# Moving the first residual add from VectorE to GpSimd, and rescheduling the layer-norm steps of the attention input and the first residual

A Trainium2 kernel in raw Bass, reviewed for correctness before it was run.

## The reference

~~~python
import numpy as np
import jax
import jax.numpy as jnp
def _softmax(x, axis=-1):
    return jax.nn.softmax(x, axis=axis)
def _gelu(x):
    return jax.nn.gelu(x, approximate=True)
def _silu(x):
    return jax.nn.silu(x)
def _sigmoid(x):
    return jax.nn.sigmoid(x)
def _layernorm(x, axis=-1, eps=1e-05):
    m = jnp.mean(x, axis=axis, keepdims=True)
    v = jnp.var(x, axis=axis, keepdims=True)
    return (x - m) / jnp.sqrt(v + eps)
def _scatter_add(tgt, idx, src, axis=0):
    return tgt.at[idx].add(src)
def _segment_sum(src, seg, n):
    return jax.ops.segment_sum(src, seg, n)
kernel_name = 'mk_perceiver_d1_seqx_r4_191c13'
def setup_inputs(seed: int=0):
    np.random.seed(seed)
    _w = jnp.asarray
    def _rec_inputs():
        import jax
        import jax.numpy as jnp
        _rk = jax.random.key(seed)
        x = -0.0003929 + 0.9999 * jax.random.normal(jax.random.fold_in(_rk, 1), (128, 32, 1024), jnp.float32)
        _lenS = 32 - jax.random.randint(jax.random.fold_in(_rk, 7), (128,), 0, max(1, 32 // 4) + 1, jnp.int32)
        _lenS2 = 257 - jax.random.randint(jax.random.fold_in(_rk, 8), (128,), 0, max(1, 257 // 4) + 1, jnp.int32)
        _ctx_1024P = jax.random.normal(jax.random.fold_in(_rk, 11), (128, 16, 256), jnp.float32)
        _ctx_1024c = jax.random.dirichlet(jax.random.fold_in(_rk, 511), 0.3 * jnp.ones((16,), jnp.float32), (128, 257))
        _ctx_1024t = jnp.einsum('bsk,bkd->bsd', _ctx_1024c, _ctx_1024P)
        _ctx_1024t = _ctx_1024t * jax.lax.rsqrt(jnp.mean(jnp.square(_ctx_1024t)) + 1e-12) * 0.953939
        ctx_1024 = -1.39393e-06 + 0.999914 * (_ctx_1024t + 0.3 * jax.random.normal(jax.random.fold_in(_rk, 611), (128, 257, 256), jnp.float32))
        _validS = jnp.arange(32)[None, :] < _lenS[:, None]
        _validS2 = jnp.arange(257)[None, :] < _lenS2[:, None]
        _causal = jnp.tril(jnp.ones((32, 32), dtype=bool))
        mask_SxS2_ff0 = jnp.where(jnp.ones((32, 257), dtype=bool), 0.0, -1000000000.0).astype(jnp.float32)
        return (x, ctx_1024, mask_SxS2_ff0)
    x, ctx_1024, mask_SxS2_ff0 = _rec_inputs()
    def _L0_xattn_setup():
        import math
        import jax, jax.numpy as jnp
        import numpy as np
        N_HEADS = 32
        N_KV_HEADS = 8
        N_REP = N_HEADS // N_KV_HEADS
        HEAD_DIM = 1024 // N_HEADS
        key = jax.random.key(seed)
        kq, kk, kv = jax.random.split(key, 3)
        B, S, T = (2, 512, 512)
        q = jax.random.normal(kq, (B, S, N_HEADS * HEAD_DIM), dtype=jnp.float32)
        k = jax.random.normal(kk, (B, T, N_KV_HEADS * HEAD_DIM), dtype=jnp.float32)
        v = jax.random.normal(kv, (B, T, N_KV_HEADS * HEAD_DIM), dtype=jnp.float32)
        mask = jnp.zeros((S, T), dtype=jnp.float32)
        return {'q': q, 'k': k, 'v': v, 'start_pos': 0, 'mask': mask}
    _L0_xattn_all = _L0_xattn_setup()
    _L0_xattn_in = {k: v for k, v in _L0_xattn_all.items() if k in ()}
    del _L0_xattn_all
    def _L0_attn_setup():
        import jax, jax.numpy as jnp
        import numpy as np
        N_STATE = 64
        SEQ_L = 1024
        BATCH, HCH = (16, 128)
        DT_MIN, DT_MAX = (0.001, 0.1)
        def _make_DPLR_HiPPO(N):
            P = np.sqrt(1 + 2 * np.arange(N))
            A = P[:, None] * P[None, :]
            A = np.tril(A) - np.diag(np.arange(N))
            nhippo = -A
            p = 0.5 * np.sqrt(2 * np.arange(1, N + 1) + 1.0)
            q = 2 * p
            S = nhippo + p[:, None] * q[None, :]
            Lambda, V = np.linalg.eig(S)
            Vc = V.conj().T
            p_t = Vc @ p
            q_t = Vc @ q.conj()
            return (Lambda, p_t, q_t, Vc)
        def _ri(z):
            return np.stack([z.real, z.imag], axis=-1).astype(np.float32)
        def _cplx(x_ri):
            return x_ri[..., 0] + 1j * x_ri[..., 1]
        def _s4_kernel(Lambda, p, q, B, Ct, step, L):
            Omega = jnp.exp(-2j * jnp.pi * (jnp.arange(L) / L))
            g = 2.0 / step * ((1.0 - Omega) / (1.0 + Omega))
            c = 2.0 / (1.0 + Omega)
            denom = g[:, None] - Lambda[None, :]
            cauchy = lambda v: (v[None, :] / denom).sum(-1)
            k00 = cauchy(Ct.conj() * B)
            k01 = cauchy(Ct.conj() * p)
            k10 = cauchy(q.conj() * B)
            k11 = cauchy(q.conj() * p)
            at_roots = c * (k00 - k01 * (1.0 / (1.0 + k11)) * k10)
            return jnp.fft.ifft(at_roots, L).real
        key = jax.random.key(seed)
        k_u, k_ct, k_b, k_d, k_ls = jax.random.split(key, 5)
        Lambda, p, q, Vc = _make_DPLR_HiPPO(N_STATE)
        u = jax.random.normal(k_u, (BATCH, HCH, SEQ_L), dtype=jnp.float32)
        Ct_ri = jax.random.normal(k_ct, (1, N_STATE, 2), dtype=jnp.float32) / np.sqrt(N_STATE)
        Bp = jax.random.normal(k_b, (N_STATE, 1), dtype=jnp.float32) / np.sqrt(N_STATE)
        D = jax.random.uniform(k_d, (1,), dtype=jnp.float32)
        log_step = jax.random.uniform(k_ls, (1,), dtype=jnp.float32, minval=np.log(DT_MIN), maxval=np.log(DT_MAX))
        return {'u': u, 'Lambda_ri': jnp.asarray(_ri(Lambda)), 'p_ri': jnp.asarray(_ri(p)), 'q_ri': jnp.asarray(_ri(q)), 'Vc_ri': jnp.asarray(_ri(Vc)), 'Ct_ri': Ct_ri, 'Bp': Bp, 'D': D, 'log_step': log_step}
    _L0_attn_all = _L0_attn_setup()
    _L0_attn_in = {k: v for k, v in _L0_attn_all.items() if k in ('Lambda_ri', 'p_ri', 'q_ri', 'Vc_ri', 'Ct_ri', 'Bp', 'D', 'log_step')}
    del _L0_attn_all
    def _L0_ffn_setup():
        import jax, jax.numpy as jnp
        import numpy as np
        IN_F = 1024
        OUT_F = 1024
        RANK = 8
        NUM_EXPERTS = 64
        TOP_K = 16
        ROUTER_DIM = 16
        ALPHA = 32
        SCALING = ALPHA / TOP_K
        BOTTLENECK = NUM_EXPERTS * RANK
        key = jax.random.key(seed)
        ks = jax.random.split(key, 5)
        x = jax.random.normal(ks[0], (4, 1024, IN_F), dtype=jnp.float32)
        bound_a = float(np.sqrt(6.0 / IN_F))
        A_w = jax.random.uniform(ks[1], (BOTTLENECK, IN_F), jnp.float32, -bound_a, bound_a)
        B_w = jax.random.normal(ks[2], (OUT_F, BOTTLENECK), dtype=jnp.float32) * 0.02
        Wq_w = jax.random.normal(ks[3], (ROUTER_DIM, IN_F), dtype=jnp.float32) * 0.02
        keys = jax.random.normal(ks[4], (NUM_EXPERTS, ROUTER_DIM), dtype=jnp.float32) * 0.01
        return {'x': x, 'A_w': A_w, 'B_w': B_w, 'Wq_w': Wq_w, 'keys': keys}
    _L0_ffn_all = _L0_ffn_setup()
    _L0_ffn_in = {k: v for k, v in _L0_ffn_all.items() if k in ('A_w', 'B_w', 'Wq_w', 'keys')}
    del _L0_ffn_all
    return {'x': x, 'ctx_1024': ctx_1024, 'mask_SxS2_ff0': mask_SxS2_ff0, 'L0_attn_Lambda_ri': _L0_attn_in['Lambda_ri'], 'L0_attn_p_ri': _L0_attn_in['p_ri'], 'L0_attn_q_ri': _L0_attn_in['q_ri'], 'L0_attn_Vc_ri': _L0_attn_in['Vc_ri'], 'L0_attn_Ct_ri': _L0_attn_in['Ct_ri'], 'L0_attn_Bp': _L0_attn_in['Bp'], 'L0_attn_D': _L0_attn_in['D'], 'L0_attn_log_step': _L0_attn_in['log_step'], 'L0_ffn_A_w': _L0_ffn_in['A_w'], 'L0_ffn_B_w': _L0_ffn_in['B_w'], 'L0_ffn_Wq_w': _L0_ffn_in['Wq_w'], 'L0_ffn_keys': _L0_ffn_in['keys']}
def reference(x, ctx_1024, mask_SxS2_ff0, L0_attn_Lambda_ri, L0_attn_p_ri, L0_attn_q_ri, L0_attn_Vc_ri, L0_attn_Ct_ri, L0_attn_Bp, L0_attn_D, L0_attn_log_step, L0_ffn_A_w, L0_ffn_B_w, L0_ffn_Wq_w, L0_ffn_keys):
    import jax
    import jax.numpy as jnp
    def _L0_xattn_ref(q, k, v, start_pos, mask):
        import math
        import jax, jax.numpy as jnp
        import numpy as np
        N_HEADS = 32
        N_KV_HEADS = 8
        N_REP = N_HEADS // N_KV_HEADS
        HEAD_DIM = 1024 // N_HEADS
        b, s, _ = q.shape
        t = k.shape[1]
        xq = q.reshape(b, s, N_KV_HEADS, N_REP, HEAD_DIM)
        xk = k.reshape(b, t, N_KV_HEADS, HEAD_DIM)
        xv = v.reshape(b, t, N_KV_HEADS, HEAD_DIM)
        scores = jnp.einsum('bsgrd,btgd->bgrst', xq, xk) / math.sqrt(HEAD_DIM)
        scores = scores + mask
        probs = jax.nn.softmax(scores.astype(jnp.float32), axis=-1).astype(q.dtype)
        out = jnp.einsum('bgrst,btgd->bsgrd', probs, xv)
        return out.reshape(b, s, N_HEADS * HEAD_DIM)
    def _L0_attn_ref(u, Lambda_ri, p_ri, q_ri, Vc_ri, Ct_ri, Bp, D, log_step):
        import jax, jax.numpy as jnp
        import numpy as np
        N_STATE = 64
        SEQ_L = 1024
        BATCH, HCH = (16, 128)
        DT_MIN, DT_MAX = (0.001, 0.1)
        def _make_DPLR_HiPPO(N):
            P = np.sqrt(1 + 2 * np.arange(N))
            A = P[:, None] * P[None, :]
            A = np.tril(A) - np.diag(np.arange(N))
            nhippo = -A
            p = 0.5 * np.sqrt(2 * np.arange(1, N + 1) + 1.0)
            q = 2 * p
            S = nhippo + p[:, None] * q[None, :]
            Lambda, V = np.linalg.eig(S)
            Vc = V.conj().T
            p_t = Vc @ p
            q_t = Vc @ q.conj()
            return (Lambda, p_t, q_t, Vc)
        def _ri(z):
            return np.stack([z.real, z.imag], axis=-1).astype(np.float32)
        def _cplx(x_ri):
            return x_ri[..., 0] + 1j * x_ri[..., 1]
        def _s4_kernel(Lambda, p, q, B, Ct, step, L):
            Omega = jnp.exp(-2j * jnp.pi * (jnp.arange(L) / L))
            g = 2.0 / step * ((1.0 - Omega) / (1.0 + Omega))
            c = 2.0 / (1.0 + Omega)
            denom = g[:, None] - Lambda[None, :]
            cauchy = lambda v: (v[None, :] / denom).sum(-1)
            k00 = cauchy(Ct.conj() * B)
            k01 = cauchy(Ct.conj() * p)
            k10 = cauchy(q.conj() * B)
            k11 = cauchy(q.conj() * p)
            at_roots = c * (k00 - k01 * (1.0 / (1.0 + k11)) * k10)
            return jnp.fft.ifft(at_roots, L).real
        L = u.shape[-1]
        Lambda = _cplx(Lambda_ri)
        p = _cplx(p_ri)
        q = _cplx(q_ri)
        Vc = _cplx(Vc_ri)
        Ct = _cplx(Ct_ri).reshape(-1)
        B = (Vc @ Bp.astype(Vc.dtype)).reshape(-1)
        step = jnp.exp(log_step)[0]
        K = _s4_kernel(Lambda, p, q, B, Ct, step, L).astype(u.dtype)
        n = 2 * L
        y = jnp.fft.irfft(jnp.fft.rfft(u, n=n) * jnp.fft.rfft(K, n=n), n=n)[..., :L]
        return y + D[0] * u
    def _L0_ffn_ref(x, A_w, B_w, Wq_w, keys):
        import jax, jax.numpy as jnp
        import numpy as np
        IN_F = 1024
        OUT_F = 1024
        RANK = 8
        NUM_EXPERTS = 64
        TOP_K = 16
        ROUTER_DIM = 16
        ALPHA = 32
        SCALING = ALPHA / TOP_K
        BOTTLENECK = NUM_EXPERTS * RANK
        q = jnp.einsum('bsd,rd->bsr', x, Wq_w)
        scores = jnp.einsum('bsr,er->bse', q, keys)
        top_vals, top_idx = jax.lax.top_k(scores, TOP_K)
        top_w = jax.nn.softmax(top_vals, axis=-1)
        gate = jnp.sum(jax.nn.one_hot(top_idx, NUM_EXPERTS, dtype=top_w.dtype) * top_w[..., None], axis=-2)
        z = jnp.einsum('bsd,nd->bsn', x, A_w)
        z = z.reshape(*z.shape[:-1], NUM_EXPERTS, RANK)
        z_gated = (z * gate[..., None]).reshape(*z.shape[:-2], BOTTLENECK)
        out = jnp.einsum('bsn,on->bso', z_gated, B_w) * SCALING
        return out
    x = x + _L0_xattn_ref(_layernorm(x, axis=-1), ctx_1024, ctx_1024, 0, mask_SxS2_ff0)
    x = x + _L0_attn_ref(_layernorm(x, axis=-1), L0_attn_Lambda_ri, L0_attn_p_ri, L0_attn_q_ri, L0_attn_Vc_ri, L0_attn_Ct_ri, L0_attn_Bp, L0_attn_D, L0_attn_log_step)
    x = x + _L0_ffn_ref(_layernorm(x, axis=-1), L0_ffn_A_w, L0_ffn_B_w, L0_ffn_Wq_w, L0_ffn_keys)
    return x
_drawn_inputs = setup_inputs
def setup_inputs(seed=0):
    import zlib
    import numpy as np
    out = dict(_drawn_inputs(seed))
    spreads = {'mask_SxS2_ff0': (0.0, 0.8)}
    factors = {'L0_attn_Lambda_ri': 8.0,
     'L0_attn_p_ri': 8.0,
     'L0_attn_q_ri': 8.0,
     'L0_attn_Vc_ri': 8.0,
     'L0_attn_Ct_ri': 8.0,
     'L0_attn_Bp': 8.0,
     'L0_ffn_Wq_w': 2.672,
     'L0_ffn_keys': 7.289}
    for name, (base, spread) in spreads.items():
        noise = np.random.default_rng([zlib.crc32(name.encode()), seed]).standard_normal(out[name].shape)
        drawn = base * np.exp(spread * noise) if base else spread * noise
        out[name] = jnp.asarray(drawn.astype(out[name].dtype))
    for name, factor in factors.items():
        out[name] = (out[name] * factor).astype(out[name].dtype)
    return out
~~~

## The kernel before

This version passed the check below.

Parts that the change does not touch are left out, as marked.

~~~python
import math
from contextlib import ExitStack
import numpy as np
import concourse.bass as bass
from concourse import mybir
F32 = mybir.dt.float32
F32R = mybir.dt.float32r
I32 = mybir.dt.int32
ALU = mybir.AluOpType
ACT = mybir.ActivationFunctionType
AX = mybir.AxisListType
BATCHES, SEQ, DIM = 128, 32, 1024
CTX_LEN, CTX_DIM = 257, 256
HEADS, GROUPS = 32, 8
REP = HEADS // GROUPS
HEAD_DIM = DIM // HEADS
P = 128
BPT = P // SEQ
TILES = BATCHES // BPT
HALVES = 2
GPH = GROUPS // HALVES
TBLK = 2
SW = CTX_LEN + 1
STEPS = BPT * GROUPS
PAIRS = STEPS // 2
PW = SW
EPS = 1e-5
STATES = 64
FREQ8 = DIM // P
EXPERTS, RANK, TOPK, ROUTER = 64, 8, 16, 16
BOTTLE = EXPERTS * RANK
ZW = BOTTLE + EXPERTS
ZB = ZW // 2
SCALING = 32 / TOPK
FC = DIM // P
BC = BOTTLE // P
STRIP = P + DIM
KPAD = 2 * P
MAX_FLOAT = 3.0e38
TABLES = [("ar", 0, 8), ("ai", 8, 16), ("br", 16, 24), ("bi", 24, 32), ("cos", 32, 160),
          ("sin", 160, 288), ("wr", 288, 352), ("wi", 352, 416)]
S4_B, S4_HAT, S4_COL, S4_ROWS = 2, 114, 120, 121
RSQRT_SEED = float(0x5F3759DF)
NEWTON = 3
LN_STEPS = 6 + 2 * NEWTON
ROUTE_STEPS = 9
CHUNKS = sorted(
# ... lines 48 to 53 left out
RING = 3
PLACED = ((0, BPT - 1), (BPT - 1, BPT))
# ... lines 56 to 76 left out
def build(nc, io):
    ctx = ExitStack()
    with ctx:
        def sb(name, shape, dt=F32):
            return ctx.enter_context(nc.sbuf_tensor(name, shape, dt))
        def sem(name):
            return ctx.enter_context(nc.semaphore(name))
# ... lines 84 to 91 left out
        xq = sb("xq", [P, DIM])
        qc = sb("qc", [P, BPT, 2, HALVES, REP, SEQ], F32R)
        qbd = sb("qbd", [P, BPT, 2, GROUPS, P], F32R)
        kt = sb("kt", [P, 2, 2, HALVES, SW], F32R)
        klow = sb("klow", [P, HALVES, SW], F32R)
        ktl = sb("ktl", [P, 2, HALVES, BPT], F32R)
        cx = sb("cx", [P, BPT, TBLK, CTX_DIM])
        ms = sb("ms", [P, 2, SW])
# ... lines 100 to 104 left out
        pts = sb("pts", [P, 4, 4 * P])
        ots = sb("ots", [P, HALVES, REP, BPT, SEQ])
        xr = sb("xr", [P, DIM])
        vl = sb("vl", [P, CTX_DIM])
        tmp = sb("tmp", [P, DIM])
        x1 = sb("x1", [P, DIM])
        un = sb("un", [P, DIM])
        qn = un[:].rearrange("p (h r c) -> p h r c", h=HALVES, r=REP)
        ut_hi = sb("ut_hi", [P, FC, P], F32R)
        ut_lo = sb("ut_lo", [P, FC, P], F32R)
# ... lines 115 to 125 left out
        def bank(name, shape=(P, 512)):
            return ctx.enter_context(nc.psum_tensor(name, list(shape), F32))
# ... lines 128 to 131 left out
        kpad = nc.dram_tensor("kpad", [KPAD + DIM], F32, kind="Internal").ap()
# ... lines 133 to 158 left out
        rd_step = sem("rd_step")
        tm_done = sem("tm_done")
        ot_done = sem("ot_done")
        oa_done = sem("oa_done")
        x1_done = sem("x1_done")
        u_ready = sem("u_ready")
        ut_done = sem("ut_done")
# ... lines 166 to 184 left out
        ln_step = [sem(f"ln_step{j}") for j in range(3)]
        passed_sp, passed_pe, passed_dve, passed_pool = (sem(f"passed_{e}") for e in ("sp", "pe", "dve", "pool"))
        c_loaded = sem("c_loaded")
        m_loaded = sem("m_loaded")
# ... lines 189 to 197 left out
        PE_A, PE_B = FC, FC + 2 * BC
        PE_KEYS, PE_ROUTER, PE_SPREAD, PE_DFT, PE_ROWS, PE_STRIP = (PE_B + j for j in range(1, 7))
        ACT_KEYS, ACT_ROUTER, ACT_STEP, ACT_STRIP = (PE_B + j for j in range(1, 5))
        SPLIT0 = 2
        SPLIT_ROUTER, SPLIT_STRIP = SPLIT0 + PE_B + 1, SPLIT0 + PE_B + 2
# ... lines 203 to 242 left out
        def _(sp):
# ... lines 244 to 279 left out
            def place_q(tile, j):
# ... lines 281 to 285 left out
                for quad in range(GPH):
                    rs = slice(HEAD_DIM * quad, HEAD_DIM * (quad + 1))
                    for place in (quad, (quad + GPH // 2) % GPH):
                        to = slice(HEAD_DIM * place, HEAD_DIM * (place + 1))
                        sp.dma_start(
                            qbd[to, b0:b1, :, quad::GPH, :].rearrange("p b a h c -> p (b a h) c").bitcast(F32),
# ... lines 292 to 299 left out
            def move_den(it, b):
                wait_apart(sp, pl_done, at(it, BPT, b + 1), passed_sp)
                wait_apart(sp, oa_done, at(it, 2, 0), passed_sp)
                wait_apart(sp, tm_done, at(it, 3, 0), passed_sp)
                for r in range(REP):
                    sp.dma_start(dn[SEQ * b:SEQ * (b + 1), r, :],
# ... lines 306 to 315 left out
            def iteration(it, att, prep, d1, d2):
# ... lines 317 to 328 left out
                for b in range(1, BPT):
# ... lines 330 to 334 left out
                    if att and b == 2:
                        wait_apart(sp, tm_done, at(it, 3, 0), passed_sp)
                        sp.dma_start(xr[:], rows(x_rows, it)).then_inc(xr_loaded, 16)
                        for c in range(BPT):
# ... lines 339 to 349 left out
                if d2:
                    wait_apart(sp, x3_done, at(it, 2, -2), passed_sp)
                    sp.dma_start(rows(out_dram, it - 2), tmp[:]).then_inc(out_stored, 16)
            run(iteration)
            sp.wait_ge(out_stored, 16 * TILES)
        @block.tensor
        def _(pe):
# ... lines 357 to 409 left out
            def last_chunk(tile):
                wait(pe, cxl_loaded, at(tile, 16, 16))
                bank_k = slot("last", 0)
                if free[bank_k]:
                    wait_apart(pe, free[bank_k][0], free[bank_k][1], passed_pe)
                for h in range(HALVES):
                    mm = pe.transpose(ps_r[bank_k][:, h * BPT:(h + 1) * BPT], cxl[:, h * P:(h + 1) * P],
                                      ident[0:BPT, 0:BPT])
                mm.then_inc(lt_done, 1)
                free[bank_k] = ll_done, at(tile, 1, 1)
            def k_chunk(tile, b):
                wait(pe, cx_loaded[b], at(tile, 16, 16))
                transposes([cx[:, b, j, h * P:(h + 1) * P] for h in range(HALVES) for j in range(TBLK)],
                           "k", b, tile, kt_done, (kl_done, at(tile, BPT, b + 1)))
            def scores(it, n):
# ... lines 425 to 452 left out
            def out_chunk(tile, h):
                wait(pe, o_done, at(tile, BPT, BPT))
                transposes([ots[:, h, r, :, :].rearrange("p b s -> p (b s)") for r in range(REP)],
                           "out", h, tile, ot_done, (oa_done, at(tile, 2, h + 1)))
            def norm_chunk(tile, kind, h, ready, done, used):
                wait(pe, ready, at(tile, 1, 1))
# ... lines 459 to 550 left out
        def _(act):
# ... lines 552 to 581 left out
            def k_high(tile, b):
                wait(act, kt_done, at(tile, BPT, b + 1))
                wait(act, s_done, at(tile, STEPS, GROUPS * (b - 1)))
                for side, rs in ((0, slice(0, P)), (1, slice(P // 2, P))):
                    copy(kt[rs, b % 2, side, :, 0:2 * P],
                         ps_r[slot("k", b)][rs, :].rearrange("p (h t) -> p h t", h=HALVES)).then_inc(kh_done, 1)
            def q_high(tile, h):
                wait(act, qt_done, at(tile, 2, h + 1))
# ... lines 590 to 592 left out
            def last_high(tile):
                wait(act, lt_done, at(tile, 1, 1))
                wait(act, kx_done, at(tile, 2 * BPT, 0))
                copy(ktl_high[:, :], ps_r[slot("last", 0)][:, 0:HALVES * BPT]).then_inc(lh_done, 1)
            def pair_copy(it, m):
                wait(act, pt_done, at(it, PAIRS, m + 1))
                wait(act, pv_done, at(it, 2 * BPT, m // 2 - 1))
                copy(pts[:, m % 4, :], ps_r[slot("pair", m)][:, :]).then_inc(pc_done, 1)
            def output(it, b):
                wait(act, pv_done, at(it, 2 * BPT, 2 * b + 2))
                wait(act, ot_done, at(it, 2, 0))
                copy(ots[:, :, :, b, :], ps_o[:, 0:2 * P].rearrange("p (h r s) -> p h r s", h=HALVES, r=REP)).then_inc(o_done, 1)
            def norm_high(tile, kind, h, ready, free, done):
                wait(act, ready, at(tile, 2, h + 1))
# ... lines 607 to 612 left out
            def keep_residual(tile):
                wait(act, x2_done, at(tile, 2, 2))
                wait(act, x3_done, at(tile, 2, 0))
                copy(x2[:, :], x1[:, :]).then_inc(xc_done, 1)
            def router_exp(tile):
                wait(act, route, at(tile, ROUTE_STEPS, 3))
# ... lines 619 to 628 left out
                        k_high(it, 1)
                    if d2 and n == 2:
                        keep_residual(it - 2)
                    if d1 and n == 4:
                        output(it - 1, BPT - 1)
                    if d2 and n == 9:
                        router_exp(it - 2)
                    if att and n == 10:
                        k_high(it, 2)
                    if att and n in (12, 20, 28):
                        output(it, n // GROUPS - 1)
                    if d1 and n in (15, 16):
                        norm_high(it - 1, "u", n - 15, ut_done, (f_done, at(it, 2, -2)), uh_done)
                    if att and n == 19:
                        k_high(it, 3)
                    if prep and n == 23:
                        last_high(it + 1)
                    if d2 and n == 17:
                        gated_high(it - 2)
                    if prep and n in (21, 22):
                        q_high(it + 1, n - 21)
                    if prep and n == 25:
                        k_high(it + 1, 0)
                    if d1 and n in (30, 31):
                        norm_high(it - 1, "z", n - 30, zt_done, (y_done, at(it, 2, 0)), zh_done)
            run(iteration)
        @block.gpsimd
        def _(pool):
            nonlocal fori
            fori = pool.Fori
            pool.memset(ident[:, :], 0.0).then_inc(su_pool, 1)
            pool.wait_ge(su_pool, 1)
            pool.affine_select(out=ident[:, :], in_=ident[:, :], compare_op=ALU.not_equal, fill=1.0,
                               base=0, pattern=[[-1, P]], channel_multiplier=1).then_inc(su_pool, 1)
            pool.memset(mirror, 0.0).then_inc(su_pool, 1)
            pool.wait_ge(su_pool, 3)
            pool.affine_select(out=mirror, in_=mirror, compare_op=ALU.not_equal, fill=1.0,
                               base=1 - P, pattern=[[1, P]], channel_multiplier=1).then_inc(su_pool, 1)
            pool.memset(ms[:, 1, :], 0.0).then_inc(su_pool, 1)
            pool.memset(qbd[:].rearrange("p a b g c -> p (a b g c)").bitcast(F32), 0.0).then_inc(su_pool, 1)
            pool.memset(kt[:, :, :, :, CTX_LEN:SW].rearrange("p a b c d -> p (a b c) d").bitcast(F32), 0.0).then_inc(su_pool, 1)
            pool.memset(klow[:, :, CTX_LEN:SW].rearrange("p a b -> p (a b)").bitcast(F32), 0.0).then_inc(su_pool, 1)
            pool.wait_ge(su_pool, 8)
            def last_column(tile, b):
                wait_apart(pool, ll_done, at(tile, 1, 1), passed_pool)
                wait_apart(pool, s_done, at(tile, STEPS, GROUPS * (b - 1)), passed_pool)
                wait_apart(pool, k_placed, at(tile, 32 * BPT, 32 * b), passed_pool)
                pool.tensor_copy(kt[:, b % 2, :, :, 2 * P], ktl[:, 0, :, b].bitcast(F32).unsqueeze(1)
                                 .broadcast_to([P, 2, HALVES])).then_inc(kx_done, 1)
                pool.tensor_copy(klow[:, :, 2 * P], ktl[:, 1, :, b].bitcast(F32)).then_inc(kx_done, 1)
            def last_probs(it, b):
                wait_apart(pool, e_done, at(it, STEPS, GROUPS * (b + 1)), passed_pool)
                wait_apart(pool, den_moved[b], at(it, 64, 0), passed_pool)
                pool.tensor_copy(den[:, b, GROUPS:2 * GROUPS], pr[:, b % 2, :, 2 * P]).then_inc(pl_done, 1)
            def last_share(tile):
                wait_apart(pool, rd_step, at(tile, 2, 2), passed_pool)
                wait_apart(pool, xr_loaded, at(tile, 80, 80), passed_pool)
                wait_apart(pool, x1_done, at(tile, 2, 0), passed_pool)
                wait_apart(pool, out_stored, at(tile, 16, -16), passed_pool)
                shape = [P, GPH, REP, HEAD_DIM]
                for h in range(HALVES):
                    v = vl[:, h * P:(h + 1) * P].rearrange("p (g d) -> p g d", g=GPH).unsqueeze(2).broadcast_to(shape)
                    w = pn[:, :, h * GPH:(h + 1) * GPH].rearrange("p r g -> p g r").unsqueeze(3).broadcast_to(shape)
                    t = tmp[:, h * 512:(h + 1) * 512].rearrange("p (g r d) -> p g r d", g=GPH, r=REP)
                    pool.tensor_tensor(t, v, w, ALU.mult).then_inc(tm_done, 1)
                wait_apart(pool, tm_done, at(tile, 3, 2), passed_pool)
                pool.tensor_tensor(tmp[:, :], tmp[:, :], xr[:, :], ALU.add).then_inc(tm_done, 1)
            def iteration(it, att, prep, d1, d2):
                if att:
                    last_column(it, 1)
                if d1:
                    last_share(it - 1)
                if att:
                    last_probs(it, 0)
                    last_column(it, 2)
                    last_probs(it, 1)
                    last_column(it, 3)
                    last_probs(it, 2)
                if prep:
                    last_column(it + 1, 0)
                if att:
                    last_probs(it, 3)
            run(iteration)
        @block.vector
        def _(dve):
            nonlocal fori
            fori = dve.Fori
            def split(lo, source, hi, done):
                return dve.tensor_tensor(lo, source, hi.bitcast(F32), ALU.subtract).then_inc(done, 1)
            dve.wait_ge(m_loaded, 16 * REP)
            dve.tensor_scalar(neg_mask[:, 0:2 * P].rearrange("p (j t) -> p j t", j=TBLK),
                              mask_raw[:, 0:2 * P].rearrange("p (t j) -> p j t", j=TBLK),
                              -1.0, None, ALU.mult).then_inc(su_split, 1)
            dve.tensor_scalar(neg_mask[:, 2 * P:CTX_LEN], mask_raw[:, 2 * P:CTX_LEN], -1.0, None,
                              ALU.mult).then_inc(su_split, 1)
            for c in range(FC):
                dve.wait_ge(su_act, c + 1)
                split(wa_lo[:, c, 0:BOTTLE], ps_r[0][:, :], wa_hi[:, c, 0:BOTTLE], su_split)
            for c in range(BC):
                for h in range(2):
                    dve.wait_ge(su_act, FC + 2 * c + h + 1)
                    cols = slice(h * 512, (h + 1) * 512)
                    dve.scalar_tensor_tensor(out=wb_lo[:, c, cols], in0=ps_r[0][:, :], scalar=SCALING,
                                             in1=wb_hi[:, c, cols].bitcast(F32), op0=ALU.mult,
                                             op1=ALU.subtract).then_inc(su_split, 1)
            dve.wait_ge(su_act, ACT_ROUTER)
            split(wa_lo[:, :, BOTTLE:ZW], ps_d[:, 0, :].rearrange("p (c e) -> p c e", e=EXPERTS),
                  wa_hi[:, :, BOTTLE:ZW], su_split)
            link = [0]
            def chain(instruction):
                link[0] += 1
                instruction.then_inc(su_s4, 1)
                dve.wait_ge(su_s4, link[0])
            def tt(out, a, b, op):
                chain(dve.tensor_tensor(out, a, b, op))
            dve.wait_ge(c_loaded, 16 * 11)
            work = [w.rearrange("p (a b) -> p a b", b=STATES)
                    for t in (x1, xr, tmp) for w in (t[:, 0:512], t[:, 512:1024])]
            dr, di, w0, w1, w2, w3 = work
            vp = w0[0:STATES, :, :].rearrange("p a b -> p (a b)")[:, 0:2 * STATES]
            tt(vp.rearrange("p (n t) -> p n t", t=2), vc_sb.rearrange("p (n t) -> p n t", t=2),
               bp_sb.unsqueeze(2).broadcast_to([STATES, STATES, 2]), ALU.mult)
            chain(dve.tensor_reduce(b_state, vp.rearrange("p (n t) -> p t n", t=2), AX.X, ALU.add))
            assert link[0] == S4_B
            dve.wait_ge(su_act, ACT_STEP)
            chain(dve.reciprocal(inv_step, log_step))
            def over_states(v):
                return v.unsqueeze(2).broadcast_to([P, FREQ8, STATES])
            def over_freqs(v):
                return v.unsqueeze(1).broadcast_to([P, FREQ8, STATES])
            lr, li = over_freqs(lam[:, 0, :]), over_freqs(lam[:, 1, :])
            br, bi = over_states(tab["br"]), over_states(tab["bi"])
            gr, gi = small[:, 368:376], small[:, 376:384]
            chain(dve.tensor_scalar(gr, tab["ar"], inv_step, 2.0, ALU.mult, ALU.mult))
            chain(dve.tensor_scalar(gi, tab["ai"], inv_step, 2.0, ALU.mult, ALU.mult))
            tt(w0, br, lr, ALU.mult)
            tt(w1, bi, li, ALU.mult)
            tt(w0, w1, w0, ALU.subtract)
            tt(dr, over_states(gr), w0, ALU.add)
            tt(w0, br, li, ALU.mult)
            tt(w1, bi, lr, ALU.mult)
            tt(w0, w1, w0, ALU.add)
            tt(di, over_states(gi), w0, ALU.subtract)
            tt(w0, dr, dr, ALU.mult)
            tt(w1, di, di, ALU.mult)
            tt(w0, w0, w1, ALU.add)
            chain(dve.reciprocal(w0, w0))
            tt(dr, dr, w0, ALU.mult)
# ... lines 777 to 782 left out
            for k, (a, b) in enumerate(((ct, bst), (ct, pp), (qq, bst), (qq, pp))):
                vr, vi, v2 = prod[:, 0, :], prod[:, 1, :], prod[:, 2, :]
                tt(vr, a[:, 0, :], b[:, 0, :], ALU.mult)
                tt(v2, a[:, 1, :], b[:, 1, :], ALU.mult)
                tt(vr, vr, v2, ALU.add)
                tt(vi, a[:, 0, :], b[:, 1, :], ALU.mult)
                tt(v2, a[:, 1, :], b[:, 0, :], ALU.mult)
                tt(vi, vi, v2, ALU.subtract)
                tt(w0, over_freqs(vr), dr, ALU.mult)
                tt(w1, over_freqs(vi), di, ALU.mult)
                tt(w0, w0, w1, ALU.add)
                chain(dve.tensor_reduce(sums[:, k, 0, :], w0, AX.X, ALU.add))
                tt(w2, over_freqs(vi), dr, ALU.mult)
                tt(w3, over_freqs(vr), di, ALU.mult)
                tt(w2, w2, w3, ALU.subtract)
                chain(dve.tensor_reduce(sums[:, k, 1, :], w2, AX.X, ALU.add))
            c8 = small[:, 896:1016].rearrange("p (k c) -> p k c", c=8)
            def cmul(o, a, b):
# ... lines 801 to 805 left out
                tt(t, a[1], b[0], ALU.mult)
                tt(c8[:, o + 1, :], c8[:, o + 1, :], t, ALU.add)
                return c8[:, o, :], c8[:, o + 1, :]
            one_w = (tab["br"], tab["bi"])
            s = [(sums[:, k, 0, :], sums[:, k, 1, :]) for k in range(4)]
            num = cmul(2, cmul(0, s[1], s[2]), one_w)
            mr, mi = cmul(4, s[3], one_w)
            chain(dve.tensor_scalar(mr, mr, 1.0, None, ALU.add))
            n2, t2 = c8[:, 6, :], c8[:, 7, :]
            tt(n2, mr, mr, ALU.mult)
            tt(t2, mi, mi, ALU.mult)
            tt(n2, n2, t2, ALU.add)
            chain(dve.reciprocal(n2, n2))
            tt(mr, mr, n2, ALU.mult)
# ... lines 820 to 833 left out
            tt(k0, k0, k1, ALU.subtract)
            chain(dve.tensor_reduce(kcol, k0, AX.X, ALU.add))
            tt(kcol[0:1, 0:1], kcol[0:1, 0:1], d_col[0:1, :], ALU.add)
            assert link[0] == S4_COL, link[0]
            dve.wait_ge(su_pe, PE_ROWS)
# ... lines 839 to 845 left out
            def maximum(it, n):
                wait(dve, s_done, at(it, STEPS, n + 1))
                wait_apart(dve, e_done, at(it, STEPS, n - 1), passed_dve)
                dve.tensor_tensor_reduce(ms[:, n % 2, 0:CTX_LEN], ps_s[n % 2][:, 0:CTX_LEN], neg_mask[:, :],
                                         1.0, MAX_FLOAT, ALU.add, ALU.min,
                                         negmax[:, n % 4:n % 4 + 1]).then_inc(ms_done, 1)
            def k_low(tile, b):
                wait(dve, kh_done, at(tile, 2 * BPT, 2 * (b + 1)))
                wait(dve, k_placed, at(tile, 32 * BPT, 32 * b))
                split(klow[:, :, 0:2 * P], ps_r[slot("k", b)][:].rearrange("p (h t) -> p h t", h=HALVES),
                      kt[:, b % 2, 0, :, 0:2 * P], kl_done)
            def q_low(tile, h):
                wait(dve, qh_done, at(tile, 2, h + 1))
                split(qc[:, :, 1, h, :, :], ps_r[slot("q", h)][:].rearrange("p (r b s) -> p b r s", r=REP, b=BPT),
                      qc[:, :, 0, h, :, :], ql_done)
            def last_low(tile):
                wait(dve, lh_done, at(tile, 1, 1))
                wait(dve, kx_done, at(tile, 2 * BPT, 0))
                split(ktl_low[:, :], ps_r[slot("last", 0)][:, 0:HALVES * BPT], ktl_high[:, :], ll_done)
            def norm_low(tile, kind, h, ready, done):
                wait(dve, ready, at(tile, 2, h + 1))
                split(ut_lo[:, 4 * h:4 * h + 4, :], ps_r[slot(kind, h)][:].rearrange("p (c t) -> p c t", c=4),
                      ut_hi[:, 4 * h:4 * h + 4, :], done)
            def gated_low(tile):
                wait(dve, gh_done, at(tile, 1, 1))
                split(zt_lo[:, :, :], ps_r[slot("g", 0)][:].rearrange("p (c t) -> p c t", c=BC), zt_hi[:, :, :], gl_done)
            def norm_step(j, tile, source, k):
                st, ln = lns[j], ln_step[j]
                vh, y, a = st[:, 14:15], st[:, 15:16], st[:, 16:17]
                if k >= 2:
                    wait_apart(dve, ln, at(tile, LN_STEPS, k), passed_dve)
                if k < 2:
                    i = dve.bn_stats(st[:, 6 * k:6 * k + 6], source[:, k * 512:(k + 1) * 512])
                elif k == 2:
                    i = dve.bn_aggr(st[:, 12:14], st[:, 0:12])
                elif k == 3:
                    i = dve.tensor_scalar(vh, st[:, 13:14], EPS, 0.5, ALU.add, ALU.mult)
                elif k == 4:
                    i = dve.tensor_scalar(y.bitcast(I32), vh.bitcast(I32), -0.5, RSQRT_SEED - 2.0 ** 22,
                                          ALU.mult, ALU.add)
                elif k < 5 + 2 * NEWTON and k % 2 == 1:
                    i = dve.scalar_tensor_tensor(out=a, in0=y, scalar=vh, in1=y, op0=ALU.mult, op1=ALU.mult)
                elif k < 5 + 2 * NEWTON:
                    i = dve.scalar_tensor_tensor(out=y, in0=a, scalar=1.5, in1=y, op0=ALU.subtract, op1=ALU.mult)
                else:
                    i = dve.tensor_scalar(st[:, 18:19], y, HEAD_DIM ** -0.5 if j == 0 else -1.0, None, ALU.mult)
                i.then_inc(ln, 1)
            def q_norm(tile, k):
                if k == 0:
                    wait(dve, x_loaded, at(tile, 16, 16))
                if k < LN_STEPS:
                    return norm_step(0, tile, xq, k)
                wait(dve, ln_step[0], at(tile, LN_STEPS, LN_STEPS))
                wait(dve, qt_done, at(tile, 2, 0))
                wait(dve, ut_done, at(tile, 2, -2))
                for h in range(HALVES):
                    dve.tensor_scalar(qn[:, h, :, :].rearrange("p r (g d) -> p g r d", g=GPH),
                                      xq[:, h * 512:(h + 1) * 512].rearrange("p (g r d) -> p g r d", g=GPH, r=REP),
                                      lns[0][:, 12:13], lns[0][:, 18:19], ALU.subtract, ALU.mult).then_inc(xq_used, 1)
            def row_norm(j, tile, k, ready=None, free=None):
                if k < LN_STEPS:
                    return norm_step(j, tile, x1, k)
                wait(dve, ln_step[j], at(tile, LN_STEPS, LN_STEPS))
                wait(dve, *free)
                dve.tensor_scalar(un[:, :], x1[:, :], lns[j][:, 12:13], lns[j][:, 18:19],
                                  ALU.subtract, ALU.mult).then_inc(ready, 1)
            def normalisers(tile):
                for b in range(BPT):
                    wait(dve, den_moved[b], at(tile, 64, 64))
                wait(dve, tm_done, at(tile, 3, 0))
                dve.reciprocal(rden, rden).then_inc(rd_step, 1)
                wait(dve, rd_step, at(tile, 2, 1))
                dve.tensor_tensor(pn, pn, rden, ALU.mult).then_inc(rd_step, 1)
            def out_half(tile, h):
                wait(dve, ot_done, at(tile, 2, h + 1))
                wait(dve, xc_done, at(tile, 1, 0))
                shape = [P, GPH, REP, HEAD_DIM]
                r = rden[:, :, h * GPH:(h + 1) * GPH].rearrange("p r g -> p g r").unsqueeze(3).broadcast_to(shape)
                dve.tensor_tensor(x1[:, h * 512:(h + 1) * 512].rearrange("p (g r d) -> p g r d", g=GPH, r=REP),
                                  ps_r[slot("out", h)][:].rearrange("p (r g d) -> p g r d", r=REP, g=GPH), r,
                                  ALU.mult).then_inc(oa_done, 1)
            def first_residual(tile, h):
                wait(dve, oa_done, at(tile, 2, h + 1))
                wait(dve, tm_done, at(tile, 3, 3))
                cols = slice(h * 512, (h + 1) * 512)
                dve.tensor_tensor(x1[:, cols], x1[:, cols], tmp[:, cols], ALU.add).then_inc(x1_done, 1)
            def second_residual(tile, h):
                wait(dve, y_done, at(tile, 2, h + 1))
                cols = slice(h * 512, (h + 1) * 512)
                dve.tensor_tensor(x1[:, cols], ps_d[:, h, :], x1[:, cols], ALU.add).then_inc(x2_done, 1)
            def third_residual(tile, h):
                wait(dve, b_done, at(tile, 2, h + 1))
                wait(dve, xc_done, at(tile, 1, 1))
                wait(dve, out_stored, at(tile, 16, 0))
                cols = slice(h * 512, (h + 1) * 512)
                dve.tensor_tensor(tmp[:, cols], ps_d[:, h, :], x2[:, cols], ALU.add).then_inc(x3_done, 1)
            def route_step(tile, k):
                if k == 0:
                    wait_apart(dve, f_done, at(tile, 2, 1), passed_dve)
                else:
                    wait_apart(dve, route, at(tile, ROUTE_STEPS, k), passed_dve)
                if k == 6:
                    wait_apart(dve, ge_done, at(tile, 1, 1), passed_dve)
                (
                    lambda: dve.tensor_copy(sc[:, 0, :], ps_d[:, 1, BOTTLE - ZB:ZB]),
                    lambda: dve.max(top[:, 0, :], sc[:, 0, :]),
                    lambda: dve.tensor_scalar(rt[:, 0:1], top[:, 0, 0:1], -1.0, None, ALU.mult),
                    lambda: dve.match_replace(sc[:, 1, :], top[:, 0, :], sc[:, 0, :], -MAX_FLOAT),
                    lambda: dve.max(top[:, 1, :], sc[:, 1, :]),
                    lambda: dve.match_replace(sc[:, 2, :], top[:, 1, :], sc[:, 1, :], -MAX_FLOAT),
                    lambda: dve.tensor_tensor(sc[:, 1, :], sc[:, 2, :], sc[:, 0, :], ALU.not_equal),
                    lambda: dve.tensor_tensor_reduce(gate, sc[:, 1, :], sc[:, 3, :], 1.0, 0.0,
                                                     ALU.mult, ALU.add, rt[:, 1:2]),
                    lambda: dve.reciprocal(rt[:, 2:3], rt[:, 1:2]),
                )[k]().then_inc(route, 1)
            def gated(tile, k):
                wait(dve, route, at(tile, ROUTE_STEPS, ROUTE_STEPS))
                wait(dve, f_done, at(tile, 2, 2 - k))
                wait(dve, gt_done, at(tile, 1, 0))
                n0, n1 = (ZB, BOTTLE) if k else (0, ZB)
                e0, e1 = n0 // RANK, n1 // RANK
                dve.scalar_tensor_tensor(
                    out=zg[:, n0:n1].rearrange("p (e r) -> p e r", r=RANK),
                    in0=ps_d[:, k, 0:n1 - n0].rearrange("p (e r) -> p e r", r=RANK), scalar=rt[:, 2:3],
                    in1=gate[:, e0:e1].unsqueeze(2).broadcast_to([P, e1 - e0, RANK]),
                    op0=ALU.mult, op1=ALU.mult).then_inc(zg_done, 1)
            q_steps = {2: (0, 1), 4: (1, 2), 5: (2, 4), 15: (4, 8), 16: (8, LN_STEPS)}
            u_steps = {10: (0, 1), 11: (1, 2), 12: (2, 6), 13: (6, 10), 14: (10, LN_STEPS)}
            z_steps = {21: (0, 1), 26: (1, 2), 27: (2, 7), 28: (7, 10), 29: (10, LN_STEPS)}
            route_steps = {7: (0, 2), 8: (2, 4), 9: (4, 6), 10: (6, ROUTE_STEPS)}
            def iteration(it, att, prep, d1, d2):
                for n in range(STEPS):
                    if att:
                        maximum(it, n)
                    if d2 and n == 0:
                        norm_low(it - 2, "z", 1, zh_done, zl_done)
                    if att and n == 3:
                        k_low(it, 1)
                    if d1 and n == 5:
                        normalisers(it - 1)
                    if d1 and n in (6, 7):
                        out_half(it - 1, n - 6)
                    if d1 and n in (8, 9):
                        first_residual(it - 1, n - 8)
                    if d2 and n in route_steps:
                        for k in range(*route_steps[n]):
                            route_step(it - 2, k)
                    if d1 and n in u_steps:
                        if n <= 11:
                            wait(dve, x1_done, at(it, 2, n - 11))
                        for k in range(*u_steps[n]):
                            row_norm(1, it - 1, k)
                    if att and n == 11:
                        k_low(it, 2)
                    if d2 and n in (12, 13):
                        gated(it - 2, 13 - n)
                    if d1 and n == 14:
                        row_norm(1, it - 1, LN_STEPS, u_ready,
                                 (zt_done, at(it, 2, -2)) if d2 else (qt_done, at(it, 2, 2)))
                    if d1 and n in (16, 17):
                        norm_low(it - 1, "u", n - 16, uh_done, ul_done)
                    if prep and n in q_steps:
                        for k in range(*q_steps[n]):
                            q_norm(it + 1, k)
                    if d2 and n == 18:
                        gated_low(it - 2)
                    if prep and n == 19:
                        q_norm(it + 1, LN_STEPS)
                    if d1 and n == 19:
                        second_residual(it - 1, 0)
                    if att and n == 20:
                        k_low(it, 3)
                    if prep and n in (22, 23):
                        q_low(it + 1, n - 22)
                    if prep and n == 24:
                        last_low(it + 1)
                    if d1 and n == 25:
                        second_residual(it - 1, 1)
                    if prep and n == 26:
                        k_low(it + 1, 0)
                    if d1 and n in z_steps:
                        if n in (21, 26):
                            wait(dve, x2_done, at(it, 2, -1 if n == 21 else 0))
                        for k in range(*z_steps[n]):
                            row_norm(2, it - 1, k)
                    if d2 and n == 28:
                        third_residual(it - 2, 0)
                    if d1 and n == 29:
                        row_norm(2, it - 1, LN_STEPS, z_ready,
                                 (qt_done, at(it, 2, 4)) if prep else (ut_done, at(it, 2, 0)))
                    if d2 and n == 30:
                        third_residual(it - 2, 1)
                    if d1 and n == 31:
                        norm_low(it - 1, "z", 0, zh_done, zl_done)
            run(iteration)
def tables():
    w = np.exp(-2j * np.pi * (FREQ8 * np.arange(P)[:, None] + np.arange(FREQ8)[None, :]) / DIM)
    dft = np.exp(2j * np.pi * np.outer(np.arange(P), np.arange(P)) / P)
    j = np.arange(P)[:, None, None] + P * np.arange(FREQ8)[None, :, None]
    tw = np.exp(2j * np.pi * j * np.arange(FREQ8)[None, None, :] / DIM).reshape(P, -1)
    a, b = 1 - w, 1 + w
    parts = [a.real, a.imag, b.real, b.imag, dft.real, dft.imag, tw.real, tw.imag]
    return np.ascontiguousarray(np.concatenate(parts, axis=1), dtype=np.float32)
INPUTS = ["x", "ctx_1024", "mask_SxS2_ff0", "L0_attn_Lambda_ri", "L0_attn_p_ri", "L0_attn_q_ri",
          "L0_attn_Vc_ri", "L0_attn_Ct_ri", "L0_attn_Bp", "L0_attn_D", "L0_attn_log_step",
          "L0_ffn_A_w", "L0_ffn_B_w", "L0_ffn_Wq_w", "L0_ffn_keys"]
def kernel(**inputs):
    import concourse.bacc as bacc
    from concourse.bass_utils import run_bass_kernel_spmd
    nc = bacc.Bacc("TRN2", target_bir_lowering=False, num_devices=1)
    arrays, io = {}, {}
    for name in INPUTS + ["tables"]:
        a = tables() if name == "tables" else np.ascontiguousarray(inputs[name])
        arrays[f"in_{name}"] = a
        io[name] = nc.dram_tensor(f"in_{name}", a.shape, mybir.dt.from_np(a.dtype), kind="ExternalInput").ap()
    io["out"] = nc.dram_tensor("out_x", (BATCHES, SEQ, DIM), F32, kind="ExternalOutput").ap()
    build(nc, io)
# ... lines 1063 to 1065 left out
~~~

## The change

VectorE is the busy engine in every iteration, so the add `x1 = x1 + tmp` moves to GpSimd. It runs there directly after `last_share`, which already builds `tmp` on that engine. GpSimd waits for each half from `out_half` through `oa_done` and signals each half through `x1_done`. VectorE then starts the first-residual norm one step earlier, at step 9, and the query-norm steps are redistributed over steps 4, 5, 15 and 16.

~~~diff
--- before.py
+++ after.py
@@ -692,13 +692,20 @@
                     t = tmp[:, h * 512:(h + 1) * 512].rearrange("p (g r d) -> p g r d", g=GPH, r=REP)
                     pool.tensor_tensor(t, v, w, ALU.mult).then_inc(tm_done, 1)
                 wait_apart(pool, tm_done, at(tile, 3, 2), passed_pool)
                 pool.tensor_tensor(tmp[:, :], tmp[:, :], xr[:, :], ALU.add).then_inc(tm_done, 1)
+            def first_residual(tile):
+                wait_apart(pool, tm_done, at(tile, 3, 3), passed_pool)
+                for h in range(HALVES):
+                    wait_apart(pool, oa_done, at(tile, 2, h + 1), passed_pool)
+                    cols = slice(h * 512, (h + 1) * 512)
+                    pool.tensor_tensor(x1[:, cols], x1[:, cols], tmp[:, cols], ALU.add).then_inc(x1_done, 1)
             def iteration(it, att, prep, d1, d2):
                 if att:
                     last_column(it, 1)
                 if d1:
                     last_share(it - 1)
+                    first_residual(it - 1)
                 if att:
                     last_probs(it, 0)
                     last_column(it, 2)
                     last_probs(it, 1)
@@ -923,13 +930,8 @@
                 r = rden[:, :, h * GPH:(h + 1) * GPH].rearrange("p r g -> p g r").unsqueeze(3).broadcast_to(shape)
                 dve.tensor_tensor(x1[:, h * 512:(h + 1) * 512].rearrange("p (g r d) -> p g r d", g=GPH, r=REP),
                                   ps_r[slot("out", h)][:].rearrange("p (r g d) -> p g r d", r=REP, g=GPH), r,
                                   ALU.mult).then_inc(oa_done, 1)
-            def first_residual(tile, h):
-                wait(dve, oa_done, at(tile, 2, h + 1))
-                wait(dve, tm_done, at(tile, 3, 3))
-                cols = slice(h * 512, (h + 1) * 512)
-                dve.tensor_tensor(x1[:, cols], x1[:, cols], tmp[:, cols], ALU.add).then_inc(x1_done, 1)
             def second_residual(tile, h):
                 wait(dve, y_done, at(tile, 2, h + 1))
                 cols = slice(h * 512, (h + 1) * 512)
                 dve.tensor_tensor(x1[:, cols], ps_d[:, h, :], x1[:, cols], ALU.add).then_inc(x2_done, 1)
@@ -968,10 +970,10 @@
                     out=zg[:, n0:n1].rearrange("p (e r) -> p e r", r=RANK),
                     in0=ps_d[:, k, 0:n1 - n0].rearrange("p (e r) -> p e r", r=RANK), scalar=rt[:, 2:3],
                     in1=gate[:, e0:e1].unsqueeze(2).broadcast_to([P, e1 - e0, RANK]),
                     op0=ALU.mult, op1=ALU.mult).then_inc(zg_done, 1)
-            q_steps = {2: (0, 1), 4: (1, 2), 5: (2, 4), 15: (4, 8), 16: (8, LN_STEPS)}
-            u_steps = {10: (0, 1), 11: (1, 2), 12: (2, 6), 13: (6, 10), 14: (10, LN_STEPS)}
+            q_steps = {4: (0, 1), 5: (1, 2), 15: (2, 6), 16: (6, LN_STEPS)}
+            u_steps = {9: (0, 1), 10: (1, 2), 11: (2, 4), 12: (4, 8), 13: (8, LN_STEPS)}
             z_steps = {21: (0, 1), 26: (1, 2), 27: (2, 7), 28: (7, 10), 29: (10, LN_STEPS)}
             route_steps = {7: (0, 2), 8: (2, 4), 9: (4, 6), 10: (6, ROUTE_STEPS)}
             def iteration(it, att, prep, d1, d2):
                 for n in range(STEPS):
@@ -984,16 +986,14 @@
                     if d1 and n == 5:
                         normalisers(it - 1)
                     if d1 and n in (6, 7):
                         out_half(it - 1, n - 6)
-                    if d1 and n in (8, 9):
-                        first_residual(it - 1, n - 8)
                     if d2 and n in route_steps:
                         for k in range(*route_steps[n]):
                             route_step(it - 2, k)
                     if d1 and n in u_steps:
-                        if n <= 11:
-                            wait(dve, x1_done, at(it, 2, n - 11))
+                        if n <= 10:
+                            wait(dve, x1_done, at(it, 2, n - 10))
                         for k in range(*u_steps[n]):
                             row_norm(1, it - 1, k)
                     if att and n == 11:
                         k_low(it, 2)
~~~

## The check

The check is the build for the chip, then a run in the instruction-level simulator with its race detector on. The run must end, and the outputs must be finite and agree with the reference within bounds. The ways it can end:

A. it passes
B. a data race: two accesses to the same memory (SBUF, PSUM or DRAM) that nothing orders, a PSUM bank conflict among them
C. a semaphore race: a wait that different increments can meet, or an increment or clear that is not ordered with a wait and can change what the wait sees
D. deadlock or hang: instructions wait on each other for ever, whether the build finds the cycle, the simulator stops, or the run times out
E. NaN or inf turns up in an output or on the way
F. wrong values: finite, but they differ from the reference by more than the check allows
G. a read of memory that was never written or still holds another tile's data, or an access out of bounds
H. the build refuses the kernel: no space, an operand or instruction that the hardware rules do not allow, or a check of the builder such as low-precision accumulation
I. the chip stops the program with an error

## The review, before the run

**`x1`, the buffer that changes hands (least trusted place).** `out_half` on VectorE writes one half per call at steps 6 and 7 and increments `oa_done`. GpSimd waits `at(tile, 2, h + 1)` on `oa_done` before each half, then increments `x1_done`. With tile = it-1 the increments bring `x1_done` to 2·it-1 and 2·it. VectorE waits `at(it, 2, n - 10)`, which is 2·it-1 at n = 9 and 2·it at n = 10.

`bn_stats` k = 0 reads columns 0:512 at n = 9, and k = 1 reads 512:1024 at n = 10. Each half is therefore waited for before it is read. While GpSimd adds half 0, VectorE may write half 1; the columns are disjoint.

Later users of `x1` are `row_norm` at n = 14, 21, 26 and 29, `second_residual`, and `keep_residual` on ScalarE. All follow the n = 10 wait, by program order or through `y_done` and `x2_done`. The next `out_half` waits `xc_done`, which lies behind the same chain.

**`tmp`.** The GpSimd add reads it after `wait_apart(pool, tm_done, at(tile, 3, 3), passed_pool)`, so the read after write on that engine is fenced. The next writer is `third_residual` on VectorE at n = 28 and 30. VectorE no longer waits for the final `tm_done` count directly. The wait for 2·it on `x1_done` at n = 10 covers it, because that increment comes after GpSimd's own `tm_done` wait and its reads of `tmp`.

In the epilogue with only `d2`, the wait was made one iteration earlier. The next `last_share` still waits for `out_stored` at 16·(tile-1), so the store of tile-2 has ended.

**Deadlock.** GpSimd runs in order, so `first_residual` now stands before `last_probs(it, 0)` and `last_column(it, 2)`. It needs VectorE only up to step 7.

- Steps 0 to 7 use batch 0 scores, whose last column was written in the previous iteration.
- Batch 1 needs `last_column(it, 1)`, which GpSimd issues before the residual.
- `last_probs(it, 0)` already had to wait for `e_done` of eight exponentials, so for step 7's maximum. The new hold is about as late as the old one.
- Batch 2 scores begin at step 16, after this hold is released.
- VectorE's wait at n = 9 needs only `last_share` and `oa_done`. The old code waited for `last_share` at n = 8.
- `normalisers` depends on denominators of tile it-1, whose `last_probs` ran in the previous GpSimd iteration.

No cycle appears.

**Semaphores.** `x1_done` has one producer in the shown code, now GpSimd, with two increments per tile. `last_share` waits for 2·tile on it, which is now the engine's own previous work. The next `oa_done` increment comes after VectorE has passed `x1_done`, so it is ordered behind GpSimd's wait. The extra `wait_apart` calls follow the existing GpSimd pattern.

**Norm schedules.** `q_steps` covers 0-1, 1-2, 2-6 and 6-12. `u_steps` covers 0-1, 1-2, 2-4, 4-8 and 8-12. `LN_STEPS` is 12, so each step runs once and in order. The final uses at n = 19 and n = 14 come later. Steps k ≥ 2 keep their `ln` waits, and `x_loaded` still guards q step 0.

**Prologue and epilogue.** `first_residual(it - 1)` is under `d1` on GpSimd, as the norm and `out_half` are on VectorE. The counts agree for tiles 0 to 31.

**Operands and numerics.** GpSimd touches only SBUF here. The Trainium skill's PSUM page forbids it PSUM, and `ps_r` is still evacuated by `out_half` on VectorE. Shapes are [128, 512] fp32, and the same add is done in place. The scratch use of `x1` and `tmp` in setup is ordered before GpSimd by VectorE's `rd_step` and `oa_done`. Sharing the SBUF port with VectorE costs time only.

**Remaining doubt.** The bodies of `wait_apart` and `run`, and parts of the SP and PE schedules, are not shown. A hidden dependence on the old position is possible but not indicated.

A 93%, B 2.5%, C 1%, D 2%, E 0.2%, F 0.6%, G 0.3%, H 0.3%, I 0.1%.

Forecast: A.

## The result

The version passed the check.

## Which parts matter

Each of these was run through the same check:

- the change without its part at lines 927 to 931 (from `def first_residual(tile, h):`) of the kernel before: passed the check
- the change without its part at lines 994 to 995 (from `if n <= 11:`) of the kernel before: failed with a data race ("RaceCondition: Single-core race (core 0) / WRITE(x1) without proper synchronization with prior op READ(x1) which is DVE instruction #274, but this WRITE is only synchronized with DVE instructions through #266. / Prior Instruction I-4483 : DVE BNStats out=[dt.float32@lns1_set:[[20, 128], [1, 6]]] in=[dt.float32@x1_set:[[1024, 128], [1, 512]]]  update:S[ln_step1]++1")

## Why

`x1` is the buffer that decides this change. Its in-place add now runs on GpSimd, while VectorE fills it before and reads it after. Two semaphores carry the order in the two directions.

**GpSimd after VectorE.** `out_half` writes one half of `x1` at n = 6 and the other at n = 7, each with `.then_inc(oa_done, 1)`. GpSimd waits `wait_apart(pool, oa_done, at(tile, 2, h + 1), passed_pool)` before each half.

**VectorE after GpSimd.** With tile = it-1, the two adds bring `x1_done` to 2·it-1 and 2·it. `u_steps` now starts `bn_stats` k = 0 at n = 9 and k = 1 at n = 10. The changed line `wait(dve, x1_done, at(it, 2, n - 10))` gives 2·it-1 at n = 9 and 2·it at n = 10, so each half is added before it is read.

A run shows that this wait is needed. With the old lines `if n <= 11` and `n - 11` kept, the waits become 2·it-2, 2·it-1 and 2·it at n = 9, 10 and 11. The first value was already reached by the tile before, and the second covers only the first half. Both `bn_stats` are then one half short. The check stopped with `WRITE(x1) without proper synchronization with prior op READ(x1)`, the read being a `DVE BNStats` that updates `ln_step1`. The only writer of `x1` outside VectorE in the printed loop code is GpSimd's add, so the pair is that add and the norm's read. Had both stayed on VectorE, its queue would have issued the add ahead of the read even with a weak count, though the Trainium skill's page VectorE: DVE Perf Modes says that issue order alone does not make a read after a write on that engine safe.

**The removed VectorE definition.** Keeping lines 927 to 931 passed. Nothing calls that function after the change, so the deletion is tidying.

**`tmp`.** The add reads `tmp` after `wait_apart(pool, tm_done, at(tile, 3, 3), passed_pool)`, a count of 3·it that `last_share(it - 1)` completes just before. `third_residual` overwrites `tmp` on VectorE at n = 28 and 30. Its old direct order through `tm_done` is gone, but the n = 10 wait for 2·it on `x1_done` comes after GpSimd's reads. Without such a full wait, the overwrite would lose this order (not run alone); whether the left-out PE and ScalarE waits would order it by another path is not shown.

**Next use of `x1`.** VectorE passes the n = 10 wait before the next iteration's `out_half`, which also waits for `keep_residual` through `xc_done`.

**Place in the GpSimd stream.** `first_residual` stands before `last_probs(it, 0)` and needs VectorE only through n = 7. Suppose it stood after `last_probs(it, 1)`. On GpSimd, `last_probs(it, 1)` would come first and wait for 16 exponentials. On VectorE, the n = 9 wait on `x1_done` comes before the maxima of steps 10 to 15. If the exponentials need those maxima, GpSimd would wait for VectorE and VectorE for GpSimd. This was not run, and the exponential's own lines are left out.

The evidence does not settle whether each other new wait is needed, nor whether the change saves time.

## On a chip

The pass says nothing of speed: the Trainium skill's SBUF page says that a VectorE instruction with two SBUF inputs contends with a GpSimd instruction that reads SBUF, and the moved add reads SBUF. Whether the shorter VectorE stream outweighs a slower add on GpSimd is shown by nothing above, and no chip run is shown.

## The review in hindsight

The forecast was right. The step that decided it is the count in the first section: "VectorE waits `at(it, 2, n - 10)`, which is 2·it-1 at n = 9 and 2·it at n = 10", set against the two increments per tile. The run with the old `n - 11` lines failed on exactly this pair, the add's write of `x1` and the `BNStats` read. Naming `x1` as the least trusted place was therefore well aimed.

The `tmp` section also did useful work. It noticed that the direct wait for the final `tm_done` count had left VectorE and found the replacement through `x1_done`.

One argument stayed loose: "The new hold is about as late as the old one" is not what excludes a cycle. What speaks against one is that `first_residual` needs VectorE only through step 7, that the printed waits of VectorE up to there name no GpSimd work placed after the residual, and that VectorE first waits for it at n = 9. The review states these facts beside it, and the run ended, so the conclusion stands.

## What to carry to other kernels

When an operation moves from one engine to another, it no longer shares one in-order queue with readers that stay behind, so recount every semaphore wait of those readers at their new steps. If a wait's target is computed from the step number, a shifted schedule and that expression must change together; here a wait one count too low turned into a data race. Look also for waits that vanish with the moved code, and find the line that still orders the other buffers they protected.
